# A change to a kernel

A Trainium2 kernel in raw Bass. Each change is traced through the code before it is run; then its result is given, and at the end why.

## The inputs

The reference program's inputs, by name, type and shape:

~~~text
x: float32 [32, 32, 256]
ctx_512: float32 [32, 257, 128]
L0_xattn_Wq: float32 [256, 256]
L0_xattn_bq: float32 [256]
L0_xattn_Wk: float32 [128, 256]
L0_xattn_bk: float32 [256]
L0_xattn_Wv: float32 [128, 256]
L0_xattn_bv: float32 [256]
L0_xattn_Wo: float32 [256, 256]
L0_xattn_bo: float32 [256]
L0_attn_gain: float32 []
L0_attn_w_q: float32 [256, 256]
L0_attn_w_k: float32 [256, 256]
L0_attn_w_v: float32 [256, 256]
L0_attn_w_o: float32 [256, 256]
L0_ffn_gate_w: float32 [8, 256]
L0_ffn_beta: float32 [8]
L0_ffn_gate_proj_w: float32 [8, 256, 512]
L0_ffn_up_proj_w: float32 [8, 256, 512]
L0_ffn_down_proj_w: float32 [8, 512, 256]
L0_ffn_shared_gate_w: float32 [1, 256, 512]
L0_ffn_shared_up_w: float32 [1, 256, 512]
L0_ffn_shared_down_w: float32 [1, 512, 256]
~~~

## The kernel

This version passes the check below. Parts that the changes do not touch are left out, as marked.

~~~python
import concourse.bass as bass
from concourse import mybir
from contextlib import ExitStack
F32 = mybir.dt.float32
F32R = mybir.dt.float32r
F16 = mybir.dt.float16
I32 = mybir.dt.int32
U32 = mybir.dt.uint32
ALU = mybir.AluOpType
ACT = mybir.ActivationFunctionType
AX = mybir.AxisListType
B, S, E = 32, 32, 256
LK, C = 257, 128
H, D = 16, 16
NE, M = 8, 512
P = 128
TOK = B * S
NT = TOK // P
SPT = P // S
G = 4
CB = 8
NCH = B // CB
CT = CB * S
LKP = LK + 1
TILES = (2 * TOK + NE * (P - 1)) // P
LN_EPS = 1e-5
MP_EPS = 1e-4
MP_MIX = 0.5 / (0.5 ** 2 + 0.5 ** 2) ** 0.5
ATT_SHIFT = -20.0
VW = S + 1
def perceiver_kernel(nc, a, out, xs_dram, ys_dram):
    ctx = ExitStack()
    with ctx:
        def sb(name, shape, dt=F32, stack=ctx):
            return stack.enter_context(nc.sbuf_tensor(name, shape, dt))
        def sem(name):
            return ctx.enter_context(nc.semaphore(name))
        bank = [ctx.enter_context(nc.psum_tensor(f"bank{i}", [P, 512], F32)) for i in range(8)]
        ident = sb("ident", [P, P])
        ident16 = sb("ident16", [P, P], F16)
        head_mask = sb("head_mask", [P, 8, 16])
        quad_mask = sb("quad_mask", [P, 4])
        tri = sb("tri", [P, P])
        ones = sb("ones", [P, P])
        iota_i = sb("iota_i", [P, 32], I32)
        iota_f = sb("iota_f", [P, 32])
        eps_ln = sb("eps_ln", [P, 1])
        shift_c = sb("shift_c", [P, 1])
        x = sb("x", [P, NT, E])
        xn = sb("xn", [P, NT, E])
        xnT = sb("xnT", [P, 2, TOK])
        acc = sb("acc", [P, NT, E])
        ln_st = sb("ln_st", [P, NT, 6])
        ln_mv = sb("ln_mv", [P, NT, 2])
        ln_rs = sb("ln_rs", [P, NT])
        wq = sb("wq", [P, 2, E])
# ... lines 57 to 116 left out
        bd = [sb(f"bd{i}", [P, 4, P], F32, sbk) for i in range(2)]
        rden = [sb(f"rden{i}", [P, 4], F32, sbk) for i in range(2)]
        oT = sb("oT", [P, 2, TOK], F32, sbk)
        sbk.close()
        sc = ExitStack()
        wdn = sb("wdn", [P, NE, 4, E], F32, sc)
        xrow = [sb(f"xrow{i}", [P, E], F32, sc) for i in range(2)]
        xT = [sb(f"xT{i}", [P, 2, P], F32, sc) for i in range(2)]
        sg = [sb(f"sg{i}", [P, M], F32, sc) for i in range(2)]
        hid = [sb(f"hid{i}", [P, M], F32, sc) for i in range(2)]
        hT = [sb(f"hT{i}", [P, 4, P], F32, sc) for i in range(2)]
        yrow = [sb(f"yrow{i}", [P, E], F32, sc) for i in range(2)]
        yg = [sb(f"yg{i}", [P, 2, E], F32, sc) for i in range(2)]
        lg = sb("lg", [P, NT, NE], F32, sc)
        sel = sb("sel", [P, NT, NE], F32, sc)
        top = sb("top", [P, NT, 8], F32, sc)
        tidx = sb("tidx", [P, NT, 8], U32, sc)
        tix = sb("tix", [P, 2, NT], F32, sc)
        oh = sb("oh", [P, 2, NT, NE], F32, sc)
        both = sb("both", [P, NT, NE], F32, sc)
        tmp = sb("tmp", [P, 2, NT, NE], F32, sc)
        gate = sb("gate", [P, 2, NT], F32, sc)
        before = sb("before", [P, NE, NT + 1], F32, sc)
# ... lines 140 to 144 left out
        tend = sb("tend", [P, NE + 1], F32, sc)
        cmpj = sb("cmpj", [P, 24, NE], F32, sc)
        te_f = sb("te_f", [P, 24], F32, sc)
        te_i = sb("te_i", [P, 24], I32, sc)
        sl_f = sb("sl_f", [P, 2, NT], F32, sc)
        sl_i = sb("sl_i", [P, 2, NT], I32, sc)
        sb("spacer", [P, 128], F32, sc)
        wgu = sb("wgu", [P, NE, 2, 2, M], F32, sc)
        sgu = sb("sgu", [P, 2, 2, M], F32, sc)
        sdn = sb("sdn", [P, 4, E], F32, sc)
        sc.close()
        def s_(names):
            return [sem(n) for n in names.split()]
        ld_x, ld_w, ld_m, ld_b, ld_s, ld_e, ld_d, zero_row, xs_zero = s_("ld_x ld_w ld_m ld_b ld_s ld_e ld_d zero_row xs_zero")
        ld_c = s_("ld_c0 ld_c1")
        pool_k, pool_c, dve_c, act_c = s_("pool_k pool_c dve_c act_c")
        ln_stat, ln_dev, ln_rows, ln_tr, ln_outA, ln_outV = s_("ln_stat ln_dev ln_rows ln_tr ln_outA ln_outV")
        res_bias = sem("res_bias")
        wkt_ps, wkt_ok, cl_ok, gwt_ok = s_("wkt_ps wkt_ok cl_ok gwt_ok")
        w4_sq, w4_rt, w4_n, w4_ps, w4_ok = s_("w4_sq w4_rt w4_n w4_ps w4_ok")
        Q_ps, q_out, q_his, q_los = s_("Q_ps q_out q_his q_los")
        QP_ps, qp_his, qp_los = s_("QP_ps qp_his qp_los")
        C_ps, c_his, c_los = s_("C_ps c_his c_los")
        V_ps, v_his, v_los = s_("V_ps v_his v_los")
        S_ps, mx, mxb, nmx, KB_ps, kb_out, exps, p_his, p_los, p_last = s_("S_ps mx mxb nmx KB_ps kb_out exps p_his p_los p_last")
        T_ps, t_out, U_ps, u_out = s_("T_ps t_out U_ps u_out")
        VL_ps, vl_out, heads_ok, CC_ps, cc_out, WO_ps, x2_ok = s_("VL_ps vl_out heads_ok CC_ps cc_out WO_ps x2_ok")
        QK_ps, qk_out, sq_ok, ss_ok, rt_ok, VT_ps, vt_out = s_("QK_ps qk_out sq_ok ss_ok rt_ok VT_ps vt_out")
        qkn_ok, qbA, qbP, SB_ps, exb, bd_ok, OB_ps, o_out, W2_ps, x3_ok = s_("qkn_ok qbA qbP SB_ps exb bd_ok OB_ps o_out W2_ps x3_ok")
        LG_ps, both_ok, RK_ps, gl_ok, ge_ok, te_ok, slot_ok, scat = s_("LG_ps both_ok RK_ps gl_ok ge_ok te_ok slot_ok scat")
        row_in, y_st, g_in = s_("row_in0 row_in1"), s_("y_st0 y_st1"), s_("g_in0 g_in1")
        XT_ps, xt_out, G_ps, GU_ps, silu_ok, hid_ok, HT_ps, ht_out, Y_ps, y_out = s_("XT_ps xt_out G_ps GU_ps silu_ok hid_ok HT_ps ht_out Y_ps y_out")
        o_ok, stored = s_("o_ok stored")
        N_SMALL, N_BIAS = 7, 4
        x_rows = a["x"].rearrange("b s e -> (b s) e").rearrange("(t p) e -> p t e", p=P)
        out_rows = out.rearrange("b s e -> (b s) e").rearrange("(t p) e -> p t e", p=P)
        c_rows = a["ctx_512"][:, 0:256, :].rearrange("b (t p) c -> p b t c", p=P)
        ps_s = bank[0:4]
        ps_t = bank[4:6]
        ps_x = bank[6]
        ps_u = bank[7]
        def wait(eng, s, v):
            if not isinstance(v, int) or v > 0:
                eng.wait_ge(s, v)
        def heads(v):
            return v.rearrange("p (h d) -> p h d", d=D)
        with nc.Block() as block:
            @block.sync
            def _(sp):
                sp.dma_start(x[:, 0:4, :], x_rows[:, 0:4, :]).then_inc(ld_x, 16)
                sp.dma_start(x[:, 4:8, :], x_rows[:, 4:8, :]).then_inc(ld_x, 16)
                sp.dma_start(wk[:, :], a["L0_xattn_Wk"]).then_inc(ld_w, 16)
                sp.dma_start(wq[:, :, :], a["L0_xattn_Wq"].rearrange("(k p) n -> p k n", p=P)).then_inc(ld_w, 16)
                sp.dma_start(wv[:, :], a["L0_xattn_Wv"]).then_inc(ld_w, 16)
                for dst, name in ((bq, "bq"), (bk, "bk")):
                    sp.dma_start(dst[:, :], a["L0_xattn_" + name].rearrange("(k p) -> p k", p=P), allow_slow_non_contiguous=True).then_inc(ld_w, 16)
                def context(c, h):
                    b0 = c * CB + 4 * h
                    for t in range(2):
                        sp.dma_start(cin[h][:, :, t, :], c_rows[:, bass.ds(b0, 4), t, :]).then_inc(ld_c[h], 16)
                    sp.dma_start(crow[h][:, :, :], a["ctx_512"][bass.ds(b0, 4), 256:257, :].rearrange("b a c -> a b c")).then_inc(ld_c[h], 16)
                context(0, 0)
                context(0, 1)
                sp.dma_start(last_all[:, :], a["ctx_512"][:, 256, :]).then_inc(ld_m, 16)
                sp.dma_start(gw[:, :], a["L0_ffn_gate_w"]).then_inc(ld_m, 16)
                for n, w in enumerate(("w_q", "w_k", "w_v", "w_o")):
                    sp.dma_start(wraw[:, n, :, :], a["L0_attn_" + w].rearrange("(o p) n -> p o n", p=P)).then_inc(ld_m, 16)
                sp.dma_start(wo[:, :, :], a["L0_xattn_Wo"].rearrange("(k p) n -> p k n", p=P)).then_inc(ld_m, 16)
                with sp.Fori(0, NCH - 1) as i:
                    for h in range(2):
                        sp.wait_ge(C_ps, i * CB + 4 * (h + 1))
                        context(i + 1, h)
                sp.wait_ge(WO_ps, NT)
                sp.dma_start(sgu[:, 0, :, :], a["L0_ffn_shared_gate_w"].rearrange("a (k p) m -> p (a k) m", p=P)).then_inc(ld_s, 16)
                sp.dma_start(sgu[:, 1, :, :], a["L0_ffn_shared_up_w"].rearrange("a (k p) m -> p (a k) m", p=P)).then_inc(ld_s, 16)
                sp.dma_start(sdn[:, :, :], a["L0_ffn_shared_down_w"].rearrange("a (k p) n -> p (a k) n", p=P)).then_inc(ld_s, 16)
                for e in range(NE):
                    sp.dma_start(wgu[:, e, 0, :, :], a["L0_ffn_gate_proj_w"][e].rearrange("(k p) m -> p k m", p=P)).then_inc(ld_e, 16)
                    sp.dma_start(wgu[:, e, 1, :, :], a["L0_ffn_up_proj_w"][e].rearrange("(k p) m -> p k m", p=P)).then_inc(ld_e, 16)
                sp.wait_ge(W2_ps, NT)
                for e in range(NE):
                    sp.dma_start(wdn[:, e, :, :], a["L0_ffn_down_proj_w"][e].rearrange("(k p) n -> p k n", p=P)).then_inc(ld_d, 16)
                def rows_in(n, s):
                    sp.dma_start(xrow[s][:, :], xs_dram[bass.ds(n * P, P), :]).then_inc(row_in[s], 16)
                def rows_out(n, s):
                    sp.wait_ge(y_out, n + 1 + NT)
                    sp.dma_start(ys_dram[bass.ds(n * P, P), :], yrow[s][:, :]).then_inc(y_st[s], 16)
                sp.wait_ge(scat, 16 * 2 * NT)
                rows_in(0, 0)
                rows_in(1, 1)
                for k in range(TILES):
                    if k + 2 < TILES:
                        sp.wait_ge(XT_ps, k + 1)
                        rows_in(k + 2, k % 2)
                    rows_out(k, k % 2)
                for t in range(NT):
                    sp.wait_ge(o_ok, t + 1)
                    sp.dma_start(out_rows[:, t, :], acc[:, t, :]).then_inc(stored, 16)
                sp.wait_ge(stored, 16 * NT)
            @block.gpsimd
            def _(pool):
                n = [0]
                def link(ins):
                    n[0] += 1
                    ins.then_inc(pool_c, 1)
                    pool.wait_ge(pool_c, n[0])
                for ap, v in ((ones, 1.0), (ident, 0.0), (tri, 1.0), (quad_mask, 1.0), (eps_ln, LN_EPS), (shift_c, ATT_SHIFT)):
                    link(pool.memset(ap[:, :], v))
                link(pool.memset(head_mask[:, :, :], 1.0))
# ... lines 254 to 261 left out
                link(pool.affine_select(out=quad_mask[:, :], in_=quad_mask[:, :], compare_op=ALU.is_ge, fill=0.0,
                                        base=S - 1, pattern=[[S, 4]], channel_multiplier=-1))
                link(pool.affine_select(out=tri[:, :], in_=tri[:, :], compare_op=ALU.is_ge, fill=0.0,
                                        base=-1, pattern=[[1, P]], channel_multiplier=-1))
                pool.iota(iota_i[:, :], pattern=[[1, 32]], base=0, channel_multiplier=0).then_inc(pool_k, 1)
                pool.dma_start(bv[:, :], a["L0_xattn_bv"].partition_broadcast(P)).then_inc(ld_b, 16)
                pool.dma_start(bo[:, :], a["L0_xattn_bo"].partition_broadcast(P)).then_inc(ld_b, 16)
                pool.dma_start(beta[:, :], a["L0_ffn_beta"].partition_broadcast(P)).then_inc(ld_b, 16)
                pool.dma_start(gain[:, :], a["L0_attn_gain"].partition_broadcast(P)).then_inc(ld_b, 16)
                pool.memset(acc[:, 0, :], 0.0).then_inc(zero_row, 1)
                pool.wait_ge(zero_row, 1)
                for j in range(TILES):
                    pool.dma_start(xs_dram[j * P:(j + 1) * P, :], acc[:, 0, :]).then_inc(xs_zero, 16)
                pool.wait_ge(ln_rows, NT)
                pool.wait_ge(ld_b, 16 * N_BIAS)
                for t in range(NT):
                    pool.tensor_tensor(out=x[:, t, :], in0=x[:, t, :], in1=bo[:, :], op=ALU.add).then_inc(res_bias, 1)
                def split(c, j):
                    g = c * CB + j
                    pool.wait_ge(exps, g * G + G)
                    wait(pool, T_ps, (g - 1) * 2)
                    pool.tensor_copy(stats[:, bass.ds(g, 1), 1, :],
                                     prob[j % 4][:, :, 256:257].rearrange("p g a -> p a g")).then_inc(p_last, 1)
                    pool.tensor_scalar(out=p_hi[j % 2][:, :, :], in0=prob[j % 4][:, :, 0:256], scalar1=1.0, scalar2=0.0,
                                       op0=ALU.mult, op1=ALU.add).then_inc(p_his, 1)
                    pool.wait_ge(p_his, g + 1)
                    pool.tensor_tensor(out=p_lo[j % 2][:, :, :], in0=prob[j % 4][:, :, 0:256], in1=p_hi[j % 2][:, :, :],
                                       op=ALU.subtract).then_inc(p_los, 1)
# ... lines 290 to 298 left out
                for t in range(NT):
                    pool.wait_ge(qkn_ok, t + 1)
                    wait(pool, SB_ps, 2 * (t - 1))
                    for b in (2, 3):
                        last = pool.tensor_scalar(out=qb[t % 2][:, :, b, :], in0=qn[t % 2][:, :].rearrange("p (h n) -> p h n", h=2),
                                                  scalar1=quad_mask[:, b:b + 1], scalar2=1.0, op0=ALU.mult, op1=ALU.mult)
                    last.then_inc(qbP, 1)
                pool.wait_ge(slot_ok, 1)
                pool.wait_ge(xs_zero, 16 * TILES)
                for t in range(NT):
                    for r in range(2):
                        pool.indirect_dma_start(xs_dram, bass.IndirectOffsetOnAxis(ap=sl_i[:, r, t:t + 1], axis=0),
                                                xn[:, t, :], None).then_inc(scat, 16)
                pool.wait_ge(y_st[0], 16 * (TILES // 2 + 1))
                pool.wait_ge(y_st[1], 16 * (TILES // 2))
                for t in range(NT):
                    wait(pool, o_ok, t - 1)
                    for r in range(2):
                        pool.indirect_dma_start(yg[t % 2][:, r, :], None, ys_dram,
                                                bass.IndirectOffsetOnAxis(ap=sl_i[:, r, t:t + 1], axis=0)).then_inc(g_in[t % 2], 16)
            @block.scalar
            def _(act):
                def copy(o, i):
                    return act.activation(o, i, ACT.Copy)
                def layer_norm(k, banks):
                    act.wait_ge(ln_stat, k + 1)
                    act.activation(ln_rs[:, :], ln_mv[:, :, 1], ACT.Sqrt, bias=eps_ln[:, 0:1]).then_inc(ln_dev, 1)
                    for h in range(2):
                        act.wait_ge(ln_tr, 4 * k + 2 * h + 1)
                        copy(xnT[:, 0, h * 512:(h + 1) * 512], banks[2 * h][:, :]).then_inc(ln_outA, 1)
                act.wait_ge(pool_k, 1)
                layer_norm(0, bank)
                act.wait_ge(w4_sq, 1)
# ... lines 332 to 338 left out
                def q_hi_(c):
                    act.wait_ge(q_out, 2 * c + 2)
                    copy(q_hi[:, :, :], q_f[:, :, :]).then_inc(q_his, 1)
                def c_hi_(c, j):
                    g = c * CB + j
                    act.wait_ge(C_ps, g + 1)
                    wait(act, S_ps, 2 * (g - 3))
                    copy(cT_hi[j % 4][:, 0:LK], ps_x[:, 0:LK]).then_inc(c_his, 1)
                def v_hi_(c, j):
                    g = c * CB + j
                    act.wait_ge(V_ps, g + 1)
                    copy(v_hi[j][:, :, :], ps_x[:, :].rearrange("p (t n) -> p t n", t=2)).then_inc(v_his, 1)
                def qp_view(t, p):
                    g, h0 = p // 2, 2 * (p % 2)
                    return t[:, :, g, h0:h0 + 2, :].rearrange("f b h q -> f h b q")
                def qp_hi_(c, p):
                    act.wait_ge(QP_ps, c * CB + p + 1)
                    if p == 0:
                        wait(act, S_ps, 2 * CB * c)
                    copy(qp_view(qp_hi, p), ps_s[p % 4][:, :].rearrange("f (h b q) -> f h b q", h=2, b=CB)).then_inc(qp_his, 1)
                def exp_(c, j, half):
                    n = c * CB + j
                    act.wait_ge(nmx, 2 * n + half + 1)
                    if half == 0:
                        wait(act, p_los, n - 3)
                        wait(act, p_last, n - 3)
                    for g in (2 * half, 2 * half + 1):
                        act.activation(prob[j % 4][:, g, :], ps_s[g][:, 0:LK], ACT.Exp, bias=negmax[j % 4][:, g:g + 1],
                                       accum_out=stats[:, bass.ds(n, 1), 0, g:g + 1]).then_inc(exps, 1)
                def step(c, j, ahead):
                    if j + 2 < CB:
                        exp_(c, j + 2, 0)
                    if j + 3 < CB:
                        c_hi_(c, j + 3)
                    if j + 2 < CB:
                        exp_(c, j + 2, 1)
                    if j + 3 < CB:
                        v_hi_(c, j + 3)
# ... lines 377 to 435 left out
                act.wait_ge(gl_ok, 1)
                act.activation(gate[:, :, :], gate[:, :, :], ACT.Exp, scale=-1.0).then_inc(ge_ok, 1)
                def silu(q):
                    s = q % 2
                    act.wait_ge(G_ps, q + 1)
                    wait(act, hid_ok, q - 1)
                    act.activation(sg[s][:, :], bank[2 * s][:, :], ACT.Silu).then_inc(silu_ok, 1)
                def hidden(q):
                    act.wait_ge(HT_ps, q + 1)
                    wait(act, Y_ps, q - 1)
                    copy(hT[q % 2][:, :, :], bank[5][:, :].rearrange("p (k n) -> p k n", k=4)).then_inc(ht_out, 1)
# ... lines 447 to 457 left out
            def _(dve):
                n = [0]
                def link(ins):
                    n[0] += 1
                    ins.then_inc(dve_c, 1)
                    dve.wait_ge(dve_c, n[0])
                def tt(o, i0, i1, op):
                    return dve.tensor_tensor(out=o, in0=i0, in1=i1, op=op)
                def layer_norm(k, banks, ready):
# ... lines 467 to 475 left out
                    for t in range(NT):
                        dve.tensor_scalar(out=xn[:, t, :], in0=x[:, t, :], scalar1=ln_mv[:, t, 0:1], scalar2=ln_rs[:, t:t + 1],
                                          op0=ALU.subtract, op1=ALU.mult).then_inc(ln_rows, 1)
                    for h in range(2):
                        dve.wait_ge(ln_tr, 4 * k + 2 * h + 2)
                        dve.tensor_copy(xnT[:, 1, h * 512:(h + 1) * 512], banks[2 * h + 1][:, :]).then_inc(ln_outV, 1)
                def x_in(t):
                    if t == 0:
                        dve.wait_ge(ld_x, 32)
                layer_norm(0, bank, x_in)
                dve.wait_ge(pool_k, 1)
                dve.tensor_copy(iota_f[:, :], iota_i[:, :]).then_inc(dve_c, 1)
                link(dve.tensor_copy(ident16[:, :], ident[:, :]))
# ... lines 489 to 493 left out
                link(last)
                dve.wait_ge(ld_w, 80)
                link(dve.tensor_copy(wv_hi[:, :], wv[:, :]))
                link(tt(wv_lo[:, :], wv[:, :], wv_hi[:, :].bitcast(F32), ALU.subtract))
# ... lines 498 to 508 left out
                def q_out_(c):
# ... lines 510 to 513 left out
                    for h in range(2):
                        dve.tensor_scalar(out=q_f[:, h, :], in0=ps_u[:, h * CT:(h + 1) * CT], scalar1=bq[:, h:h + 1],
                                          scalar2=float(D) ** -0.5, op0=ALU.add, op1=ALU.mult).then_inc(q_out, 1)
                    dve.wait_ge(q_his, c + 1)
                    tt(q_lo[:, :, :], q_f[:, :, :], q_hi[:, :, :].bitcast(F32), ALU.subtract).then_inc(q_los, 1)
                def c_lo_(c, j):
                    dve.wait_ge(c_his, c * CB + j + 1)
                    tt(cT_lo[j % 4][:, 0:LK], ps_x[:, 0:LK], cT_hi[j % 4][:, 0:LK].bitcast(F32), ALU.subtract).then_inc(c_los, 1)
                def v_lo_(c, j):
                    dve.wait_ge(v_his, c * CB + j + 1)
                    tt(v_lo[j][:, :, :], ps_x[:, :].rearrange("p (t n) -> p t n", t=2), v_hi[j][:, :, :], ALU.subtract).then_inc(v_los, 1)
                def qp_view(t, p):
                    g, h0 = p // 2, 2 * (p % 2)
                    return t[:, :, g, h0:h0 + 2, :].rearrange("f b h q -> f h b q")
                def qp_lo_(c, p):
                    dve.wait_ge(qp_his, c * CB + p + 1)
                    for h in range(2):
                        last = tt(qp_view(qp_lo, p)[:, h, :, :], ps_s[p % 4][:, h * CT:(h + 1) * CT].rearrange("f (b q) -> f b q", b=CB),
                                  qp_view(qp_hi, p)[:, h, :, :].bitcast(F32), ALU.subtract)
                    last.then_inc(qp_los, 1)
# ... lines 534 to 556 left out
                def t_out_(c, j, kt):
                    g = c * CB + j
                    dve.wait_ge(T_ps, 2 * g + kt + 1)
                    wait(dve, U_ps, g - 1)
                    dve.tensor_copy(pT[j % 2][:, kt, :, :].rearrange("p s n -> p (s n)").bitcast(U32),
                                    ps_t[kt][:, :].bitcast(U32)).then_inc(t_out, 1)
# ... lines 563 to 571 left out
                def step(c, j):
                    if j + 2 < CB:
                        max_(c, j + 2, 0)
                    t_out_(c, j, 0)
                    if j + 2 < CB:
                        max_(c, j + 2, 1)
                    t_out_(c, j, 1)
                    if j + 3 < CB:
                        c_lo_(c, j + 3)
                    u_out_(c, j)
                    if j + 3 < CB:
                        v_lo_(c, j + 3)
                def prelude(c, tail):
# ... lines 585 to 606 left out
                    if tail:
                        step(c - 1, CB - 1)
                    step(c, 0)
                    step(c, 1)
                dve.wait_ge(ld_m, 16 * N_SMALL)
                dve.wait_ge(ld_b, 16 * N_BIAS)
                dve.wait_ge(xs_zero, 16 * TILES)
                for w in range(4):
                    tt(wsq[:, 2 * w:2 * w + 2, :], wraw[:, w, :, :], wraw[:, w, :, :], ALU.mult).then_inc(dve_c, 1)
                n[0] += 4
                dve.wait_ge(dve_c, n[0])
                dve.tensor_reduce(wss[:, :, :], wsq.rearrange("p (w o) n -> p w o n", o=2), axis=AX.X, op=ALU.add).then_inc(w4_sq, 1)
                dve.wait_ge(w4_rt, 1)
                link(dve.tensor_scalar(out=wsc[:, :, :], in0=wsc[:, :, :], scalar1=E ** -0.5, scalar2=MP_EPS, op0=ALU.mult, op1=ALU.add))
                link(dve.reciprocal(wsc[:, :, :], wsc[:, :, :]))
                link(dve.tensor_scalar(out=wsc[:, :, :], in0=wsc[:, :, :], scalar1=gain[:, 0:1], scalar2=E ** -0.5, op0=ALU.mult, op1=ALU.mult))
                for w in range(4):
                    for o in range(2):
                        dve.tensor_scalar(out=wraw[:, w, o, :], in0=wraw[:, w, o, :], scalar1=wsc[:, w, o:o + 1], scalar2=None,
                                          op0=ALU.mult).then_inc(w4_n, 1)
                dve.wait_ge(wkt_ps, 2)
                dve.tensor_copy(gwT[:, :, :], bank[5][:, 0:16].rearrange("p (k e) -> p k e", k=2)).then_inc(gwt_ok, 1)
                link(dve.tensor_copy(clT[:, :], bank[5][:, 32:64]))
                dve.tensor_copy(clb[:, :, :], clT[:, :].rearrange("p (b a) -> p b a", a=1).to_broadcast([P, B, S])).then_inc(cl_ok, 1)
                prelude(0, False)
                with dve.Fori(0, NCH - 1) as i:
# ... lines 633 to 648 left out
                for t in range(NT):
                    dve.wait_ge(VL_ps, t + 1)
                    tt(heads(vl[t % 2][:, :]), heads(bank[t % 4][:, 0:E]),
                       sp_tok[:, 1, t, :].rearrange("p (h a) -> p h a", a=1).to_broadcast([P, H, D]), ALU.mult).then_inc(vl_out, 1)
                    dve.wait_ge(vl_out, t + 1)
                    link(tt(acc[:, t, :], acc[:, t, :], vl[t % 2][:, :], ALU.add))
                    link(tt(heads(acc[:, t, :]), heads(acc[:, t, :]),
                            rsum[:, t, :].rearrange("p (h a) -> p h a", a=1).to_broadcast([P, H, D]), ALU.mult))
                    tt(acc[:, t, :], acc[:, t, :], bv[:, :], ALU.add).then_inc(heads_ok, 1)
                dve.wait_ge(res_bias, NT)
                def x2_(t):
                    dve.wait_ge(WO_ps, t + 1)
                    tt(x[:, t, :], x[:, t, :], bank[t % 4][:, 0:E], ALU.add).then_inc(x2_ok, 1)
                    dve.wait_ge(x2_ok, t + 1)
                layer_norm(1, bank, x2_)
                link(dve.memset(vT[:, :, :, S:VW], 1.0))
                link(dve.memset(vT[:, :, B:B + 2, 0:S], 0.0))
                for t in range(NT):
                    dve.wait_ge(sq_ok, t + 1)
                    dve.tensor_reduce(ss[:, t, :], sq[t % 2][:, :].rearrange("p (h d) -> p h d", d=D), axis=AX.X, op=ALU.add).then_inc(ss_ok, 1)
                dve.wait_ge(rt_ok, 1)
                link(dve.tensor_scalar(out=rn[:, :, :], in0=rn[:, :, :], scalar1=D ** -0.5, scalar2=MP_EPS, op0=ALU.mult, op1=ALU.add))
# ... lines 671 to 680 left out
                def mask_(u):
                    dve.wait_ge(exb, u + 1)
                    wait(dve, OB_ps, u - 1)
                    tt(bd[u % 2][:, :, :], ex[u % 2][:, :, :],
                       head_mask[:, :, :].rearrange("p n (a k) -> p a (n k)", a=1).to_broadcast([P, 4, P]), ALU.mult).then_inc(bd_ok, 1)
                def o_(u):
                    t, h = u // 2, u % 2
                    dve.wait_ge(OB_ps, u + 1)
                    blk = bank[4 + u % 4][:, 0:4 * 3 * VW].rearrange("p (b n) -> p b n", b=4)
                    link(dve.reciprocal(rden[u % 2][:, :], blk[:, :, S]))
                    tt(oT[:, h, t * P:(t + 1) * P].rearrange("p (b s) -> p b s", b=4), blk[:, :, 0:S],
                       rden[u % 2][:, :].rearrange("p (b a) -> p b a", a=1).to_broadcast([P, 4, S]), ALU.mult).then_inc(o_out, 1)
                norm_(0)
                norm_(1)
# ... lines 695 to 705 left out
                def x3_(t):
                    dve.wait_ge(W2_ps, t + 1)
                    link(tt(xn[:, t, :], xn[:, t, :], bank[t % 4][:, 0:E], ALU.add))
                    dve.scalar_tensor_tensor(out=x[:, t, :], in0=xn[:, t, :], scalar=MP_MIX, in1=x[:, t, :], op0=ALU.mult,
                                             op1=ALU.add).then_inc(x3_ok, 1)
                    dve.wait_ge(x3_ok, t + 1)
                layer_norm(2, bank, x3_)
# ... lines 713 to 725 left out
                link(last)
                tt(both[:, :, :], oh[:, 0, :, :], oh[:, 1, :, :], ALU.add).then_inc(both_ok, 1)
                for r in range(2):
                    last = tt(tmp[:, r, :, :], oh[:, r, :, :], lg[:, :, :], ALU.mult)
                link(last)
                dve.tensor_reduce(gate[:, :, :], tmp[:, :, :, :], axis=AX.X, op=ALU.add).then_inc(gl_ok, 1)
                link(dve.memset(cz[:, :, 0:1], 0.0))
                link(dve.memset(cm[:, :, :], 1.0))
# ... lines 734 to 744 left out
                link(dve.tensor_scalar(out=sel[:, 1, :], in0=tend[:, 0:NE], scalar1=float(P), scalar2=None, op0=ALU.mult))
                link(tt(slot[:, :, :], before[:, :, 0:NT].rearrange("p e t -> p t e"), sel[:, 1:2, :].to_broadcast([P, NT, NE]), ALU.add))
                link(tt(slot[:, :, :], slot[:, :, :], bank[4][:, 128:192].rearrange("p (t e) -> p t e", t=NT), ALU.add))
                for r in range(2):
                    last = tt(tmp[:, r, :, :], oh[:, r, :, :], slot[:, :, :], ALU.mult)
                link(last)
                link(dve.tensor_reduce(sl_f[:, :, :], tmp[:, :, :, :], axis=AX.X, op=ALU.add))
                dve.tensor_copy(sl_i[:, :, :], sl_f[:, :, :]).then_inc(slot_ok, 1)
                link(tt(cmpj[:, :, :], iota_f[:, 0:24].rearrange("p (j a) -> p j a", a=1).to_broadcast([P, 24, NE]),
                        tend[:, 1:NE + 1].rearrange("p (a e) -> p a e", a=1).to_broadcast([P, 24, NE]), ALU.is_ge))
                link(dve.tensor_reduce(te_f[:, :], cmpj[:, :, :], axis=AX.X, op=ALU.add))
                dve.tensor_scalar(out=te_i[:, :], in0=te_f[:, :], scalar1=float(NE - 1), scalar2=None, op0=ALU.min).then_inc(te_ok, 1)
                dve.wait_ge(ge_ok, 1)
                link(dve.tensor_scalar(out=gate[:, :, :], in0=gate[:, :, :], scalar1=1.0, scalar2=None, op0=ALU.add))
                link(dve.reciprocal(gate[:, :, :], gate[:, :, :]))
                def up(q):
                    s = q % 2
                    dve.wait_ge(silu_ok, q + 1)
                    dve.wait_ge(GU_ps, q + 1)
                    wait(dve, HT_ps, q - 1)
                    tt(hid[s][:, :], sg[s][:, :], bank[2 * s + 1][:, :], ALU.mult).then_inc(hid_ok, 1)
                def xt_(k):
                    dve.wait_ge(XT_ps, k + 1)
                    dve.tensor_copy(xT[k % 2][:, :, :], bank[4][:, 0:256].rearrange("p (k n) -> p k n", k=2)).then_inc(xt_out, 1)
                def y_(q):
                    s = q % 2
                    dve.wait_ge(Y_ps, q + 1)
                    if q < NT:
                        tt(acc[:, q, :], x[:, q, :], bank[6 + s][:, 0:E], ALU.add).then_inc(y_out, 1)
                    else:
                        wait(dve, y_st[s], (q - NT) // 2 * 16)
                        dve.tensor_copy(yrow[s][:, :], bank[6 + s][:, 0:E]).then_inc(y_out, 1)
                up(0)
                for q in range(NT - 1):
                    up(q + 1)
                    y_(q)
                y_(NT - 1)
                xt_(0)
                xt_(1)
                up(NT)
                for k in range(TILES):
                    if k + 2 < TILES:
                        xt_(k + 2)
                    if k + 1 < TILES:
                        up(NT + k + 1)
                    y_(NT + k)
                for t in range(NT):
                    dve.wait_ge(g_in[t % 2], 32 * (t // 2 + 1))
                    link(dve.scalar_tensor_tensor(out=acc[:, t, :], in0=yg[t % 2][:, 0, :], scalar=gate[:, 0, t:t + 1], in1=acc[:, t, :],
                                                  op0=ALU.mult, op1=ALU.add))
                    dve.scalar_tensor_tensor(out=acc[:, t, :], in0=yg[t % 2][:, 1, :], scalar=gate[:, 1, t:t + 1], in1=acc[:, t, :],
                                             op0=ALU.mult, op1=ALU.add).then_inc(o_ok, 1)
            @block.tensor
            def _(pe):
                def mm(o, l, r, first=True, last=True):
                    return pe.matmul(o, l, r, start=first, stop=last)
                def layer_norm(k, banks):
                    for h in range(2):
                        pe.wait_ge(ln_rows, NT * k + 4 * h + 4)
                        for f in range(2):
                            for t in range(4):
                                last = pe.transpose(banks[2 * h + f][:, t * P:(t + 1) * P], xn[:, 4 * h + t, f * P:(f + 1) * P], ident[:, :])
                            last.then_inc(ln_tr, 1)
                pe.wait_ge(pool_k, 1)
                pe.wait_ge(ld_w, 80)
                for k in range(2):
                    last = pe.transpose(bank[4][:, k * P:(k + 1) * P], wk[:, k * P:(k + 1) * P], ident[:, :])
                last.then_inc(wkt_ps, 1)
                layer_norm(0, bank)
                pe.wait_ge(ld_m, 16 * N_SMALL)
                for k in range(2):
                    pe.transpose(bank[5][:, 8 * k:8 * k + 8], gw[:, k * P:(k + 1) * P], ident[0:NE, 0:NE])
                pe.transpose(bank[5][:, 32:64], last_all[:, :], ident[0:B, 0:B]).then_inc(wkt_ps, 1)
                pe.wait_ge(w4_n, 8)
                pe.wait_ge(ln_outA, 2)
# ... lines 820 to 827 left out
                def split3(o, l_hi, l_lo, r_hi, r_lo):
                    mm(o, l_hi, r_hi, True, False)
                    mm(o, l_hi, r_lo, False, False)
                    return mm(o, l_lo, r_hi, False, True)
                def q_(c):
                    wait(pe, u_out, (c - 1) * CB + CB - 2)
                    for h in range(2):
                        for k in range(2):
                            last = mm(ps_u[:, h * CT:(h + 1) * CT], wq[:, k, h * P:(h + 1) * P], xnT[:, k, bass.ds(c * CT, CT)], k == 0, k == 1)
                    last.then_inc(Q_ps, 1)
                def kb_(c):
                    pe.wait_ge(q_out, 2 * c + 2)
                    for t in range(2):
                        for k in range(2):
                            last = mm(ps_u[:, t * H + 8 * k:t * H + 8 * k + 8], q_f[:, k, t * P:(t + 1) * P], bkm[:, k, :])
                    last.then_inc(KB_ps, 1)
                def c_(c, j):
                    if j % 4 == 0:
                        pe.wait_ge(ld_c[j // 4], (c + 1) * 48)
                    wait(pe, v_los, c * CB + j)
                    for t in range(2):
                        pe.transpose(ps_x[:, t * P:(t + 1) * P], cin[j // 4][:, j % 4, t, :], ident[:, :])
                    pe.transpose(ps_x[:, 256:257], crow[j // 4][0:1, j % 4, :], ident[0:1, 0:1]).then_inc(C_ps, 1)
                def v_(c, j):
                    pe.wait_ge(c_his, c * CB + j + 1)
                    pe.wait_ge(c_los, c * CB + j + 1)
                    for t in range(2):
                        k = slice(t * P, (t + 1) * P)
                        last = split3(ps_x[:, t * E:(t + 1) * E], cT_hi[j % 4][:, k], cT_lo[j % 4][:, k], wv_hi[:, :], wv_lo[:, :])
                    last.then_inc(V_ps, 1)
# ... lines 858 to 904 left out
                def step(c, j):
                    if j + 2 < CB:
                        s_half(c, j + 2, 0)
                    t_(c, j, 0)
                    if j + 2 < CB:
                        s_half(c, j + 2, 1)
                    t_(c, j, 1)
                    if j + 3 < CB:
                        c_(c, j + 3)
                    u_(c, j)
                    if j + 3 < CB:
                        v_(c, j + 3)
# ... lines 917 to 1021 left out
                def expert(k):
                    te[k] = pe.value_load(te_i[0:1, k:k + 1], min_val=0, max_val=NE - 1)
                def up_half(q, n):
                    s = q % 2
                    if n == 0:
                        wait(pe, silu_ok, q - 1)
                        if q >= NT:
                            pe.wait_ge(xt_out, q - NT + 1)
                    else:
                        wait(pe, hid_ok, q - 1)
                    for k in range(2):
                        if q < NT:
                            l, r = xnT[:, k, q * P:(q + 1) * P], sgu[:, n, k, :]
                        else:
                            l = xT[s][:, k, :]
                            r = wgu[:, bass.ds(te[q - NT], 1), n, k, :].rearrange("p a m -> p (a m)")
                        last = mm(bank[2 * s + n][:, :], l, r, k == 0, k == 1)
                    last.then_inc(G_ps if n == 0 else GU_ps, 1)
                def hidden(q):
                    pe.wait_ge(hid_ok, q + 1)
                    wait(pe, ht_out, q)
                    for k in range(4):
                        last = pe.transpose(bank[5][:, k * P:(k + 1) * P], hid[q % 2][:, k * P:(k + 1) * P], ident[:, :])
                    last.then_inc(HT_ps, 1)
                def down(q):
                    s = q % 2
                    pe.wait_ge(ht_out, q + 1)
                    wait(pe, y_out, q - 1)
                    for k in range(4):
                        if q < NT:
                            r = sdn[:, k, :]
                        else:
                            r = wdn[:, bass.ds(te[q - NT], 1), k, :].rearrange("p a m -> p (a m)")
                        last = mm(bank[6 + s][:, 0:E], hT[s][:, k, :], r, k == 0, k == 3)
                    last.then_inc(Y_ps, 1)
                def rows(k):
                    pe.wait_ge(row_in[k % 2], (k // 2 + 1) * 16)
                    wait(pe, xt_out, k)
                    for f in range(2):
                        last = pe.transpose(bank[4][:, f * P:(f + 1) * P], xrow[k % 2][:, f * P:(f + 1) * P], ident[:, :])
                    last.then_inc(XT_ps, 1)
                pe.wait_ge(ld_s, 16 * 3)
                up_half(0, 0)
                up_half(0, 1)
                pe.wait_ge(both_ok, 1)
                mm(bank[4][:, 64:128], ones[:, :], both[:, :, :].rearrange("p t e -> p (t e)"))
# ... lines 1068 to 1078 left out
                rows(1)
                pe.wait_ge(ld_e, 16 * 2 * NE)
                up_half(NT, 0)
                expert(1)
                up_half(NT, 1)
                pe.wait_ge(ld_d, 16 * NE)
                for k in range(TILES):
                    q = NT + k
# ... lines 1087 to 1096 left out
_INS = ['x', 'ctx_512', 'L0_xattn_Wq', 'L0_xattn_bq', 'L0_xattn_Wk', 'L0_xattn_bk', 'L0_xattn_Wv', 'L0_xattn_bv',
# ... lines 1098 to 1100 left out
def kernel(**inputs):
# ... lines 1102 to 1105 left out
    nc = _bacc.Bacc("TRN2", target_bir_lowering=False, num_devices=1)
    arrays, aps = {}, {}
    for name in _INS:
        v = _np.ascontiguousarray(inputs[name])
        if v.ndim == 0:
            v = v.reshape(1)
        arrays[f"in_{name}"] = v
        aps[name] = nc.dram_tensor(f"in_{name}", v.shape, _mybir.dt.from_np(v.dtype), kind="ExternalInput").ap()
    out = nc.dram_tensor("out_0", (B, S, E), F32, kind="ExternalOutput").ap()
    xs = nc.dram_tensor("routed_rows", [TILES * P, E], F32).ap()
    ys = nc.dram_tensor("expert_rows", [TILES * P, E], F32).ap()
    perceiver_kernel(nc, aps, out, xs, ys)
    r = _run(nc, [arrays], core_ids=[0])
    return r.results[0]["out_0"]
~~~

## The check

Each version is built for the chip and then run in the instruction-level simulator with its race detector on. The run must end, and the outputs must be finite and agree with the reference within bounds. A version can fail by a data race, a semaphore race, a deadlock, NaN or inf, wrong values, a read of memory that it has not written, or a refusal by the build. The simulator fills memory that was never written with NaN and refuses most reads of bytes that still belong to an earlier tile. The race detector takes semaphore waits and drains, with what follows from them, as order. Queue order serves between TensorE's matmuls and transposes, except in the row-tile case below; on another engine it does not order a compute instruction's write after an earlier compute instruction's read, whatever the distance. It also counts as data races, when nothing orders them, two engines on one PSUM bank and 32-partition quadrant, reads included; two matmuls from different row tiles of one tiling mode into one bank and quadrant; and two Pool instructions in which different Q7 cores both read or both write the same 16 partitions, the cores being counted from each operand's start partition. A wait on an engine's compute instruction covers its earlier compute instructions. Most reads of SBUF or PSUM bytes last written under another tensor's name are refused, padding included.

## Change 1, to the kernel above

~~~diff
--- before.py
+++ after.py
@@ -28,7 +28,9 @@
 MP_MIX = 0.5 / (0.5 ** 2 + 0.5 ** 2) ** 0.5
 ATT_SHIFT = -20.0
 VW = S + 1
-def perceiver_kernel(nc, a, out, xs_dram, ys_dram):
+RW = E + 8
+NR = 4
+def perceiver_kernel(nc, a, out, xs_dram):
     ctx = ExitStack()
     with ctx:
         def sb(name, shape, dt=F32, stack=ctx):
@@ -47,7 +49,9 @@
         eps_ln = sb("eps_ln", [P, 1])
         shift_c = sb("shift_c", [P, 1])
         x = sb("x", [P, NT, E])
-        xn = sb("xn", [P, NT, E])
+        xrows = sb("xrows", [P, NT, RW])
+        xn = xrows[:, :, 0:E]
+        pad_row = sb("pad_row", [P, RW])
         xnT = sb("xnT", [P, 2, TOK])
         acc = sb("acc", [P, NT, E])
         ln_st = sb("ln_st", [P, NT, 6])
@@ -120,13 +124,14 @@
         sbk.close()
         sc = ExitStack()
         wdn = sb("wdn", [P, NE, 4, E], F32, sc)
-        xrow = [sb(f"xrow{i}", [P, E], F32, sc) for i in range(2)]
+        xrow = [sb(f"xrow{i}", [P, RW], F32, sc) for i in range(NR)]
+        ghit = [sb(f"ghit{i}", [P, 2], F32, sc) for i in range(2)]
+        gsel = [sb(f"gsel{i}", [P, 1], F32, sc) for i in range(NR)]
         xT = [sb(f"xT{i}", [P, 2, P], F32, sc) for i in range(2)]
         sg = [sb(f"sg{i}", [P, M], F32, sc) for i in range(2)]
         hid = [sb(f"hid{i}", [P, M], F32, sc) for i in range(2)]
         hT = [sb(f"hT{i}", [P, 4, P], F32, sc) for i in range(2)]
         yrow = [sb(f"yrow{i}", [P, E], F32, sc) for i in range(2)]
-        yg = [sb(f"yg{i}", [P, 2, E], F32, sc) for i in range(2)]
         lg = sb("lg", [P, NT, NE], F32, sc)
         sel = sb("sel", [P, NT, NE], F32, sc)
         top = sb("top", [P, NT, 8], F32, sc)
@@ -148,14 +153,14 @@
         te_i = sb("te_i", [P, 24], I32, sc)
         sl_f = sb("sl_f", [P, 2, NT], F32, sc)
         sl_i = sb("sl_i", [P, 2, NT], I32, sc)
-        sb("spacer", [P, 128], F32, sc)
+        sb("spacer", [P, 640], F32, sc)
         wgu = sb("wgu", [P, NE, 2, 2, M], F32, sc)
         sgu = sb("sgu", [P, 2, 2, M], F32, sc)
         sdn = sb("sdn", [P, 4, E], F32, sc)
         sc.close()
         def s_(names):
             return [sem(n) for n in names.split()]
-        ld_x, ld_w, ld_m, ld_b, ld_s, ld_e, ld_d, zero_row, xs_zero = s_("ld_x ld_w ld_m ld_b ld_s ld_e ld_d zero_row xs_zero")
+        ld_x, ld_w, ld_m, ld_b, ld_s, ld_e, ld_d, xs_pad = s_("ld_x ld_w ld_m ld_b ld_s ld_e ld_d xs_pad")
         ld_c = s_("ld_c0 ld_c1")
         pool_k, pool_c, dve_c, act_c = s_("pool_k pool_c dve_c act_c")
         ln_stat, ln_dev, ln_rows, ln_tr, ln_outA, ln_outV = s_("ln_stat ln_dev ln_rows ln_tr ln_outA ln_outV")
@@ -172,12 +177,13 @@
         QK_ps, qk_out, sq_ok, ss_ok, rt_ok, VT_ps, vt_out = s_("QK_ps qk_out sq_ok ss_ok rt_ok VT_ps vt_out")
         qkn_ok, qbA, qbP, SB_ps, exb, bd_ok, OB_ps, o_out, W2_ps, x3_ok = s_("qkn_ok qbA qbP SB_ps exb bd_ok OB_ps o_out W2_ps x3_ok")
         LG_ps, both_ok, RK_ps, gl_ok, ge_ok, te_ok, slot_ok, scat = s_("LG_ps both_ok RK_ps gl_ok ge_ok te_ok slot_ok scat")
-        row_in, y_st, g_in = s_("row_in0 row_in1"), s_("y_st0 y_st1"), s_("g_in0 g_in1")
+        row_in = s_("row_in0 row_in1 row_in2 row_in3")
+        g_hit, g_sel, added, info_ok = s_("g_hit g_sel added info_ok")
         XT_ps, xt_out, G_ps, GU_ps, silu_ok, hid_ok, HT_ps, ht_out, Y_ps, y_out = s_("XT_ps xt_out G_ps GU_ps silu_ok hid_ok HT_ps ht_out Y_ps y_out")
-        o_ok, stored = s_("o_ok stored")
+        stored = sem("stored")
         N_SMALL, N_BIAS = 7, 4
         x_rows = a["x"].rearrange("b s e -> (b s) e").rearrange("(t p) e -> p t e", p=P)
-        out_rows = out.rearrange("b s e -> (b s) e").rearrange("(t p) e -> p t e", p=P)
+        out_rows = out[0:TOK, :].rearrange("(t p) e -> p t e", p=P)
         c_rows = a["ctx_512"][:, 0:256, :].rearrange("b (t p) c -> p b t c", p=P)
         ps_s = bank[0:4]
         ps_t = bank[4:6]
@@ -210,6 +216,9 @@
                 for n, w in enumerate(("w_q", "w_k", "w_v", "w_o")):
                     sp.dma_start(wraw[:, n, :, :], a["L0_attn_" + w].rearrange("(o p) n -> p o n", p=P)).then_inc(ld_m, 16)
                 sp.dma_start(wo[:, :, :], a["L0_xattn_Wo"].rearrange("(k p) n -> p k n", p=P)).then_inc(ld_m, 16)
+                sp.wait_ge(pool_k, 3)
+                sp.dma_start(xs_dram.rearrange("(j p) e -> p j e", p=P),
+                             pad_row[:, :].rearrange("p (a e) -> p a e", a=1).to_broadcast([P, TILES, RW])).then_inc(xs_pad, 16)
                 with sp.Fori(0, NCH - 1) as i:
                     for h in range(2):
                         sp.wait_ge(C_ps, i * CB + 4 * (h + 1))
@@ -224,22 +233,21 @@
                 sp.wait_ge(W2_ps, NT)
                 for e in range(NE):
                     sp.dma_start(wdn[:, e, :, :], a["L0_ffn_down_proj_w"][e].rearrange("(k p) n -> p k n", p=P)).then_inc(ld_d, 16)
-                def rows_in(n, s):
-                    sp.dma_start(xrow[s][:, :], xs_dram[bass.ds(n * P, P), :]).then_inc(row_in[s], 16)
-                def rows_out(n, s):
-                    sp.wait_ge(y_out, n + 1 + NT)
-                    sp.dma_start(ys_dram[bass.ds(n * P, P), :], yrow[s][:, :]).then_inc(y_st[s], 16)
-                sp.wait_ge(scat, 16 * 2 * NT)
-                rows_in(0, 0)
-                rows_in(1, 1)
-                for k in range(TILES):
-                    if k + 2 < TILES:
-                        sp.wait_ge(XT_ps, k + 1)
-                        rows_in(k + 2, k % 2)
-                    rows_out(k, k % 2)
-                for t in range(NT):
-                    sp.wait_ge(o_ok, t + 1)
+                def rows_in(n):
+                    sp.dma_start(xrow[n % NR][:, :], xs_dram[n * P:(n + 1) * P, :]).then_inc(row_in[n % NR], 16)
+                for t in range(NT):
+                    sp.wait_ge(y_out, t + 1)
                     sp.dma_start(out_rows[:, t, :], acc[:, t, :]).then_inc(stored, 16)
+                    if t == NT // 2:
+                        sp.wait_ge(scat, 16 * 2 * NT)
+                        for n in range(NR):
+                            rows_in(n)
+                for n in range(NR, TILES):
+                    sp.wait_ge(XT_ps, n - NR + 1)
+                    sp.wait_ge(g_hit, n - NR + 1)
+                    sp.wait_ge(added, 16 * (n - NR + 1))
+                    rows_in(n)
+                sp.wait_ge(added, 16 * TILES)
                 sp.wait_ge(stored, 16 * NT)
             @block.gpsimd
             def _(pool):
@@ -268,10 +276,10 @@
                 pool.dma_start(bo[:, :], a["L0_xattn_bo"].partition_broadcast(P)).then_inc(ld_b, 16)
                 pool.dma_start(beta[:, :], a["L0_ffn_beta"].partition_broadcast(P)).then_inc(ld_b, 16)
                 pool.dma_start(gain[:, :], a["L0_attn_gain"].partition_broadcast(P)).then_inc(ld_b, 16)
-                pool.memset(acc[:, 0, :], 0.0).then_inc(zero_row, 1)
-                pool.wait_ge(zero_row, 1)
-                for j in range(TILES):
-                    pool.dma_start(xs_dram[j * P:(j + 1) * P, :], acc[:, 0, :]).then_inc(xs_zero, 16)
+                link(pool.memset(xrows[:, :, E:RW], 0.0))
+                pool.iota(xrows[:, :, E:E + 1].bitcast(I32), pattern=[[P, NT], [0, 1]], base=0, channel_multiplier=1).then_inc(pool_k, 1)
+                link(pool.memset(pad_row[:, :], 0.0))
+                pool.iota(pad_row[:, E:E + 1].bitcast(I32), pattern=[[1, 1]], base=TOK, channel_multiplier=1).then_inc(pool_k, 1)
                 pool.wait_ge(ln_rows, NT)
                 pool.wait_ge(ld_b, 16 * N_BIAS)
                 for t in range(NT):
@@ -304,18 +312,18 @@
                                                   scalar1=quad_mask[:, b:b + 1], scalar2=1.0, op0=ALU.mult, op1=ALU.mult)
                     last.then_inc(qbP, 1)
                 pool.wait_ge(slot_ok, 1)
-                pool.wait_ge(xs_zero, 16 * TILES)
+                pool.wait_ge(xs_pad, 16)
+                pool.wait_ge(info_ok, 1)
                 for t in range(NT):
                     for r in range(2):
                         pool.indirect_dma_start(xs_dram, bass.IndirectOffsetOnAxis(ap=sl_i[:, r, t:t + 1], axis=0),
-                                                xn[:, t, :], None).then_inc(scat, 16)
-                pool.wait_ge(y_st[0], 16 * (TILES // 2 + 1))
-                pool.wait_ge(y_st[1], 16 * (TILES // 2))
-                for t in range(NT):
-                    wait(pool, o_ok, t - 1)
-                    for r in range(2):
-                        pool.indirect_dma_start(yg[t % 2][:, r, :], None, ys_dram,
-                                                bass.IndirectOffsetOnAxis(ap=sl_i[:, r, t:t + 1], axis=0)).then_inc(g_in[t % 2], 16)
+                                                xrows[:, t, :], None).then_inc(scat, 16)
+                pool.wait_ge(stored, 16 * NT)
+                for n in range(TILES):
+                    pool.wait_ge(y_out, NT + n + 1)
+                    wait(pool, added, 16 * n)
+                    pool.indirect_dma_start(out, bass.IndirectOffsetOnAxis(ap=xrow[n % NR][:, E:E + 1].bitcast(I32), axis=0),
+                                            yrow[n % 2][:, :], None, compute_op=ALU.add).then_inc(added, 16)
             @block.scalar
             def _(act):
                 def copy(o, i):
@@ -610,7 +618,6 @@
                     step(c, 1)
                 dve.wait_ge(ld_m, 16 * N_SMALL)
                 dve.wait_ge(ld_b, 16 * N_BIAS)
-                dve.wait_ge(xs_zero, 16 * TILES)
                 for w in range(4):
                     tt(wsq[:, 2 * w:2 * w + 2, :], wraw[:, w, :, :], wraw[:, w, :, :], ALU.mult).then_inc(dve_c, 1)
                 n[0] += 4
@@ -750,13 +757,15 @@
                 link(last)
                 link(dve.tensor_reduce(sl_f[:, :, :], tmp[:, :, :, :], axis=AX.X, op=ALU.add))
                 dve.tensor_copy(sl_i[:, :, :], sl_f[:, :, :]).then_inc(slot_ok, 1)
+                dve.wait_ge(ge_ok, 1)
+                link(dve.tensor_scalar(out=gate[:, :, :], in0=gate[:, :, :], scalar1=1.0, scalar2=None, op0=ALU.add))
+                dve.wait_ge(pool_k, 3)
+                dve.tensor_copy(xrows[:, :, E + 1:E + 3], tidx[:, :, 0:2])
+                dve.reciprocal(xrows[:, :, E + 3:E + 5].rearrange("p t r -> p r t"), gate[:, :, :]).then_inc(info_ok, 1)
                 link(tt(cmpj[:, :, :], iota_f[:, 0:24].rearrange("p (j a) -> p j a", a=1).to_broadcast([P, 24, NE]),
                         tend[:, 1:NE + 1].rearrange("p (a e) -> p a e", a=1).to_broadcast([P, 24, NE]), ALU.is_ge))
                 link(dve.tensor_reduce(te_f[:, :], cmpj[:, :, :], axis=AX.X, op=ALU.add))
                 dve.tensor_scalar(out=te_i[:, :], in0=te_f[:, :], scalar1=float(NE - 1), scalar2=None, op0=ALU.min).then_inc(te_ok, 1)
-                dve.wait_ge(ge_ok, 1)
-                link(dve.tensor_scalar(out=gate[:, :, :], in0=gate[:, :, :], scalar1=1.0, scalar2=None, op0=ALU.add))
-                link(dve.reciprocal(gate[:, :, :], gate[:, :, :]))
                 def up(q):
                     s = q % 2
                     dve.wait_ge(silu_ok, q + 1)
@@ -765,15 +774,23 @@
                     tt(hid[s][:, :], sg[s][:, :], bank[2 * s + 1][:, :], ALU.mult).then_inc(hid_ok, 1)
                 def xt_(k):
                     dve.wait_ge(XT_ps, k + 1)
+                    row = xrow[k % NR]
+                    dve.scalar_tensor_tensor(out=ghit[k % 2][:, :], in0=row[:, E + 1:E + 3], scalar=te_f[:, k:k + 1], in1=row[:, E + 3:E + 5],
+                                             op0=ALU.is_equal, op1=ALU.mult).then_inc(g_hit, 1)
                     dve.tensor_copy(xT[k % 2][:, :, :], bank[4][:, 0:256].rearrange("p (k n) -> p k n", k=2)).then_inc(xt_out, 1)
+                    dve.wait_ge(g_hit, k + 1)
+                    dve.tensor_reduce(gsel[k % NR][:, :], ghit[k % 2][:, :], axis=AX.X, op=ALU.add).then_inc(g_sel, 1)
                 def y_(q):
                     s = q % 2
                     dve.wait_ge(Y_ps, q + 1)
                     if q < NT:
                         tt(acc[:, q, :], x[:, q, :], bank[6 + s][:, 0:E], ALU.add).then_inc(y_out, 1)
                     else:
-                        wait(dve, y_st[s], (q - NT) // 2 * 16)
-                        dve.tensor_copy(yrow[s][:, :], bank[6 + s][:, 0:E]).then_inc(y_out, 1)
+                        k = q - NT
+                        wait(dve, added, 16 * (k - 1))
+                        dve.wait_ge(g_sel, k + 1)
+                        dve.tensor_scalar(out=yrow[s][:, :], in0=bank[6 + s][:, 0:E], scalar1=gsel[k % NR][:, 0:1], scalar2=None,
+                                          op0=ALU.mult).then_inc(y_out, 1)
                 up(0)
                 for q in range(NT - 1):
                     up(q + 1)
@@ -788,12 +805,6 @@
                     if k + 1 < TILES:
                         up(NT + k + 1)
                     y_(NT + k)
-                for t in range(NT):
-                    dve.wait_ge(g_in[t % 2], 32 * (t // 2 + 1))
-                    link(dve.scalar_tensor_tensor(out=acc[:, t, :], in0=yg[t % 2][:, 0, :], scalar=gate[:, 0, t:t + 1], in1=acc[:, t, :],
-                                                  op0=ALU.mult, op1=ALU.add))
-                    dve.scalar_tensor_tensor(out=acc[:, t, :], in0=yg[t % 2][:, 1, :], scalar=gate[:, 1, t:t + 1], in1=acc[:, t, :],
-                                             op0=ALU.mult, op1=ALU.add).then_inc(o_ok, 1)
             @block.tensor
             def _(pe):
                 def mm(o, l, r, first=True, last=True):
@@ -1055,10 +1066,10 @@
                         last = mm(bank[6 + s][:, 0:E], hT[s][:, k, :], r, k == 0, k == 3)
                     last.then_inc(Y_ps, 1)
                 def rows(k):
-                    pe.wait_ge(row_in[k % 2], (k // 2 + 1) * 16)
+                    pe.wait_ge(row_in[k % NR], (k // NR + 1) * 16)
                     wait(pe, xt_out, k)
                     for f in range(2):
-                        last = pe.transpose(bank[4][:, f * P:(f + 1) * P], xrow[k % 2][:, f * P:(f + 1) * P], ident[:, :])
+                        last = pe.transpose(bank[4][:, f * P:(f + 1) * P], xrow[k % NR][:, f * P:(f + 1) * P], ident[:, :])
                     last.then_inc(XT_ps, 1)
                 pe.wait_ge(ld_s, 16 * 3)
                 up_half(0, 0)
@@ -1111,9 +1122,8 @@
             v = v.reshape(1)
         arrays[f"in_{name}"] = v
         aps[name] = nc.dram_tensor(f"in_{name}", v.shape, _mybir.dt.from_np(v.dtype), kind="ExternalInput").ap()
-    out = nc.dram_tensor("out_0", (B, S, E), F32, kind="ExternalOutput").ap()
-    xs = nc.dram_tensor("routed_rows", [TILES * P, E], F32).ap()
-    ys = nc.dram_tensor("expert_rows", [TILES * P, E], F32).ap()
-    perceiver_kernel(nc, aps, out, xs, ys)
+    out = nc.dram_tensor("out_0", (TOK + P, E), F32, kind="ExternalOutput").ap()
+    xs = nc.dram_tensor("routed_rows", [TILES * P, RW], F32).ap()
+    perceiver_kernel(nc, aps, out, xs)
     r = _run(nc, [arrays], core_ids=[0])
-    return r.results[0]["out_0"]
+    return r.results[0]["out_0"][0:TOK].reshape(B, S, E)
~~~

### Trace

1. The diff, in order.
- Constants RW=264 and NR=4; `ys_dram` is dropped.
- `xn` becomes a view of `xrows` [P,8,264]; `pad_row` [P,264] is new.
- `xrow` has four slots of 264; `ghit` (2) and `gsel` (4) are new; `yg` is gone; the spacer goes from 128 to 640.
- Semaphores: `zero_row`, `xs_zero`, `y_st` (2), `g_in` (2) and `o_ok` go. `xs_pad`, two more `row_in`, `g_hit`, `g_sel`, `added` and `info_ok` come. Seven out, seven in.
- SP: one DMA pads `xs_dram`; `acc` is stored early; `rows_in` runs four deep.
- Pool: memset and iota into `xrows` and `pad_row`; the scatter carries 264 columns; an accumulating scatter goes into `out`.
- DVE: the gate is finished earlier and written into `xrows`; `xt_` adds `ghit`/`gsel`; `y_` scales; the final combine is removed.
- PE: `rows` uses k % NR.
- Host: `out_0` is (1152, 256), and its first 1024 rows are returned.

2. Layout. Before the spacer the `sc` stack loses 4096 bytes of `yg` and gains 4*1056-2*1024 = 2176 for `xrow`, plus 32 bytes of data for the small tiles. That is -1888 by data size alone. The spacer adds 2048, so `wgu` starts at least 160 bytes higher relative to the stack base. `wgu` and `sgu`, loaded after `WO_ps`, therefore do not move down onto self-attention buffers. The persistent part grows by 256+1056 bytes. The total cannot be formed, because declarations are left out, and the growth is about 1.5 KiB.

3. Header values. The iota into `xrows[:, :, E:E + 1]` gives 128t+p, matching the row order of `out_rows`. `pad_row` gives 1024+p. Each iota follows a linked memset. SP and DVE both wait for `pool_k` 3, which needs all three increments. Waits for `pool_k` 1 are still met by the first one, since all three come in order from Pool. Columns E:RW are disjoint from the `xn` bytes that DVE writes. The removed `xs_zero` wait on DVE protected only `acc[:, 0, :]`, whose memset is gone too.

4. Could the scatter into `xs_dram` run against the padding, or read headers too early? Pool waits `slot_ok`, `xs_pad` 16 and `info_ok` 1. The info reciprocal comes after `dve.tensor_copy(xrows[:, :, E + 1:E + 3], ...)`, and a wait on it covers that copy. `gate` is linked before the reciprocal. Moving `ge_ok` above `te_ok` leaves ACT needing only `gl_ok`, which is incremented earlier. The ACT lines before that wait are partly left out.

5. Start of routing. SP waits `y_out` 1 to 5, storing tiles 0 to 4, then `scat` 256, then loads rows 0 to 3, then stores 5 to 7. Could PE wait for row 0 before shared tile 4 is done? The exact place of `rows(0)` is left out. `rows(1)` needs `xt_out` 1, which DVE gives only after `y_(NT - 1)`, so it at least lies after the shared work. The printed lines show no cycle.

6. Row slots. For n=4 SP waits `XT_ps` 1, `g_hit` 1 and `added` 16. The readers of slot 0 are PE's transposes, DVE's header read and the offset read of accumulating DMA 0, and all three are covered. At n=22 the waits are 19, 19 and 304, covering tile 18. Each `row_in` semaphore has one load in flight: its next load needs the `XT_ps` of the tile that consumed the earlier one.

7. `ghit[k % 2]`: does DVE overwrite it while an earlier reduce still reads? For k=2, the reader is the reduce in `xt_(0)`. `xt_(1)` waits `g_hit` 2, whose instruction follows that reduce, so the wait covers it. A middle trip, k=10, is covered by the wait for `g_hit` 10 in `xt_(9)`. The last, k=22, is covered by 22 in `xt_(21)`.

8. `gsel[k % NR]`: `xt_(4)` overwrites what `y_(NT)` read. `XT_ps` 5 follows `row_in[0]` 32, which follows `added` 16, which follows `y_out` 9, incremented by that very read. For k=22 the chain goes through `added` 304 and `y_out` 27, the read of tile 18. Ordered.

9. `yrow`: at k=2 DVE waits `added` 16, meaning DMA 0 has landed; at k=22 it waits 336, so DMA 20 has. Pool waits `added` 16n before issuing n, so accumulations never overlap. This also answers the Trainium skill's warning in "DMA: Bandwidth & Descriptors" that concurrent accumulates lose additions. `stored` 128 orders them after the plain stores. Progress: DMA k-2 needs only `y_` of k-2, so no cycle appears.

10. Indices within one accumulating DMA. A tile holds one expert's tokens, each at most once, plus pads 1024+p that differ by partition. Duplicates do not arise. The SWDGE queue is the one the skill allows for accumulate.

11. Values. `te_f` is unclamped, yet a tile with 8 contains only pads. A pad has header indices 0,0 and gates 0,0, so `gsel` is 0 even for expert 0. Real rows match exactly one of their two experts and take that gate. Zero input rows give a finite expert output, hence zero in `yrow`.

12. Who writes `out` rows 1024 to 1151 before they are read? `out_rows = out[0:TOK, :]` covers rows 0 to 1023 only, and no other plain write to `out` exists. There are 23*128 = 2944 slots and 2048 routed rows, so 896 pad slots exist for any input. Each sends a zero to row 1024+p by `compute_op=ALU.add`. The skill's DMA page states that the accumulate reads its destination and writes it later. The first pad on a partition therefore reads a row of `out_0` that nothing has written. Slicing `[0:TOK]` hides the result from the comparison, but not the read; NaN plus 0 stays NaN in those rows. Whether the runner clears output buffers is not in the printed lines.

13. Weighing. Slot reuse, ordering of accumulations, gate arithmetic and progress all close. The remaining place is the read-modify-write of the 128 surplus rows of `out_0`, met by the first tile with a pad on every schedule. The expectation is a refusal for a read of unwritten DRAM, with NaN as the alternate form. If output buffers begin as zeros, the version would pass, and the `stored` wait together with `wait(pool, added, 16 * n)` would be what carries it.

Verdict before the run: it reads memory that it has not written, or goes out of bounds (chance of passing: 46 in 100).

### Result

The version passed the check. It also gave the right result on a Trainium2 chip.

## Why change 1 passed

A near version failed with a data race:

~~~text
RaceCondition: Single-core race (core 0)
READ(ghit0) without proper synchronization with prior op WRITE(ghit0) which is DVE instruction #1009, but this READ is only synchronized with DVE instructions through #1007.
Prior Instruction I-3199 : DVE TensorScalarPtr out=[dt.float32@ghit0_set:[[2, 128], [1, 2]]] in=[dt.float32@xrow2_set+257:[[264, 128], [1, 2]], dt.float32@te_f_set+2:[[24, 128], [1, 1]], dt.float32@xrow2_set+259:[[264, 128], [1, 2]]] op0=AluOpType.is_equal reverse0=False op1=AluOpType.mult reverse1=False apply_transpose=False is_tensor_scalar_addr=False is_scalar_tensor_tensor=True is_tensor_tensor_scan=False negate_second_output=False  update:S[g_hit]++1
[cut]
~~~

From that version to this one:

~~~diff
--- before.py
+++ after.py
@@ -127,5 +127,5 @@
         xrow = [sb(f"xrow{i}", [P, RW], F32, sc) for i in range(NR)]
         ghit = [sb(f"ghit{i}", [P, 2], F32, sc) for i in range(2)]
-        gsel = [sb(f"gsel{i}", [P, 1], F32, sc) for i in range(2)]
+        gsel = [sb(f"gsel{i}", [P, 1], F32, sc) for i in range(NR)]
         xT = [sb(f"xT{i}", [P, 2, P], F32, sc) for i in range(2)]
         sg = [sb(f"sg{i}", [P, M], F32, sc) for i in range(2)]
@@ -775,8 +775,10 @@
                 def xt_(k):
                     dve.wait_ge(XT_ps, k + 1)
-                    dve.tensor_copy(xT[k % 2][:, :, :], bank[4][:, 0:256].rearrange("p (k n) -> p k n", k=2)).then_inc(xt_out, 1)
                     row = xrow[k % NR]
                     dve.scalar_tensor_tensor(out=ghit[k % 2][:, :], in0=row[:, E + 1:E + 3], scalar=te_f[:, k:k + 1], in1=row[:, E + 3:E + 5],
                                              op0=ALU.is_equal, op1=ALU.mult).then_inc(g_hit, 1)
+                    dve.tensor_copy(xT[k % 2][:, :, :], bank[4][:, 0:256].rearrange("p (k n) -> p k n", k=2)).then_inc(xt_out, 1)
+                    dve.wait_ge(g_hit, k + 1)
+                    dve.tensor_reduce(gsel[k % NR][:, :], ghit[k % 2][:, :], axis=AX.X, op=ALU.add).then_inc(g_sel, 1)
                 def y_(q):
                     s = q % 2
@@ -786,8 +788,7 @@
                     else:
                         k = q - NT
-                        dve.tensor_reduce(gsel[s][:, :], ghit[s][:, :], axis=AX.X, op=ALU.add).then_inc(g_sel, 1)
                         wait(dve, added, 16 * (k - 1))
                         dve.wait_ge(g_sel, k + 1)
-                        dve.tensor_scalar(out=yrow[s][:, :], in0=bank[6 + s][:, 0:E], scalar1=gsel[s][:, 0:1], scalar2=None,
+                        dve.tensor_scalar(out=yrow[s][:, :], in0=bank[6 + s][:, 0:E], scalar1=gsel[k % NR][:, 0:1], scalar2=None,
                                           op0=ALU.mult).then_inc(y_out, 1)
                 up(0)
~~~

The tightest place is the gate path on DVE, where `xt_` runs two tiles ahead of `y_` while `ghit` has two slots. The version keeps it right by reducing inside `xt_`, directly after `dve.wait_ge(g_hit, k + 1)`. The result goes to `gsel[k % NR]`, which `y_` reads after `dve.wait_ge(g_sel, k + 1)`.

The near version reduced `ghit[s]` in `y_` with no wait on `g_hit`. Its message names the write through `xrow2`, `te_f_set+2` and `ghit0`, so k = 2. The reader is cut off; it is likely the reduce in `y_(NT)`, issued after `xt_(2)`. That reduce would also take tile 2's hits for tile 0 (value not run), so a wait alone would not have repaired it. The move does.

More than two `gsel` slots are then needed, since `xt_(2)` precedes `y_(NT)`: three values are live at once, and the version uses `NR`, four. Slot reuse at k = 4 is ordered through `XT_ps` 5, `row_in[0]` 32, `added` 16 and `y_out` 9.

The deciding rule is the message's: a DVE read needs a wait or an explicit drain that covers the DVE write. The Trainium skill's VectorE page agrees that the DRAIN after every DVE op does not make such a read safe, but says one intervening DVE op removed the stale read. In the near version the product in `up` intervenes, so there the chip's exposure is clearer from the wrong slot.

The trace in hindsight. The trace went wrong in what it drew from this sentence of step 12: "The first pad on a partition therefore reads a row of `out_0` that nothing has written." It correctly found that `out_rows = out[0:TOK, :]` stores only 1024 rows and that 896 zero pad rows are accumulated beyond them. It then turned an unprinted starting state of `kind="ExternalOutput"` memory into an expected refusal, although it admitted the gap. The run refused nothing; whether the buffer starts initialised or that read is not tested remains undetermined.

The printed code bounds the effect: pads go to 1024+p, real rows are stored first behind `pool.wait_ge(stored, 16 * NT)`, and `[0:TOK]` drops the rest.

Steps 7 and 8 closed slot reuse correctly with right counts. They examined only overwrites, however. No step named as read-after-write waits `dve.wait_ge(g_hit, k + 1)` before the reduce and `dve.wait_ge(g_sel, k + 1)` before the scaling, nor why `gsel` needs more than two slots. The other wait counts stand.

To carry over. When a small per-tile value is produced in a stage that runs two tiles ahead, check both the wait on the producing DVE instruction before its DVE reader and whether the slot still holds that tile when read. Do not turn an unprinted initial state of an output buffer into the verdict when the code discards the affected rows.
